# A change to a kernel

A Trainium2 kernel in raw Bass. Each change is traced through the code before it is run; then its result is given, and at the end why.

## The inputs

From the reference program:

~~~python
kernel_name = 'mk_sandwich_d1_jaxref_r4_8ac30d'
~~~

The reference program's inputs, by name, type and shape:

~~~text
L0_attn_x: float32 [4, 512, 512]
L0_attn_Wq: float32 [16, 32, 32]
L0_attn_Wdkv: float32 [16, 128, 32]
L0_attn_Wuk: float32 [16, 128, 32]
L0_attn_Wuv: float32 [16, 128, 32]
L0_attn_ln_g: float32 [16, 128]
L0_attn_ln_b: float32 [16, 128]
L0_attn_Wo_h: float32 [16, 32, 32]
L0_attn_Wo: float32 [512, 512]
L0_attn_bo: float32 [512]
L0_ffn_w_gate: int8 [512, 2048]
L0_ffn_w_up: int8 [512, 2048]
L0_ffn_w_down: int8 [2048, 512]
L0_ffn_s_gate: float32 [2048]
L0_ffn_s_up: float32 [2048]
L0_ffn_s_down: float32 [512]
~~~

## The kernel

This version passes the check below. Parts that the changes do not touch are left out, as marked.

~~~python
import math
from contextlib import ExitStack
import concourse.bass as bass
from concourse import mybir
P = 128
BATCH, SEQ, EMB = 4, 512, 512
HEADS, HD, LAT = 16, 32, 128
INTER = 2048
TOKENS = BATCH * SEQ
TILES = TOKENS // P
SEQ_TILES = SEQ // P
UNITS = BATCH * HEADS
GROUPS = EMB // P
GH = P // HD
ITILES = INTER // P
CHUNK = 512
CTILES = CHUNK // P
STACK = 3 * HD
EPS = 1e-5
QUADS = BATCH * GROUPS
# ... lines 21 to 36 stand in the diff
    if isinstance(value, int) and value <= 0:
        return
    eng.wait_ge(sem, value)
def wait_apart(eng, sem, value, tally):
# ... lines 41 to 49 left out
A_UNITS = [((a,), 3) for a in range(GH)] + [((a,), 2) for a in range(GH)] + [((0, 1), 1), ((2, 3), 1),
# ... lines 51 to 53 left out
B_AT, C_AT, EVAC_AT = 17, ((0, 23), (1, 30), (3, 30), (2, 30)), 32
# ... lines 55 to 57 left out
LEAD = 8
EARLY_LOW = 7
WARM = 8
MIX_AT = [113 + 11 * t for t in range(7)] + [186, 190, 193, 196, 199, 205, 209, 213, 217]
# ... lines 62 to 67 stand in the diff
def projection(slot, stages):
    step, at = divmod(slot + LEAD * ASLOTS, ASLOTS)
    for when, lag, fn in stages:
        if when == at and 0 <= step - lag < TILES:
# ... lines 72 to 74 left out
def mixing(slot, stages):
    for at, fn in stages:
        for t in range(TILES):
            if slot == MIX_AT[t] + (at if t < 7 else (at + 1) // 2):
                fn(t)
def feeding(slot, stages):
    for at, fn in stages:
        i, rest = divmod(slot - FEED_AT - at, 2)
        if rest == 0 and 0 <= i < ITILES:
            fn(i, i, i % 2)
def due(slot, at):
    n, rest = divmod(slot - at, ASLOTS)
    return n if rest == 0 and 0 <= n < QUADS else None
def block_kernel(nc, x, Wq, Wdkv, Wuk, Wuv, ln_g, ln_b, Wo_h, Wo, bo, w_gate, w_up, w_down,
                 s_gate, s_up, s_down, out):
    f32, f16, bf16 = mybir.dt.float32, mybir.dt.float16, mybir.dt.bfloat16
    ALU, ACT, AX = mybir.AluOpType, mybir.ActivationFunctionType, mybir.AxisListType
    ctx = ExitStack()
    with ctx:
        def sb(name, shape, dt):
            return ctx.enter_context(nc.sbuf_tensor(name, shape, dt))
        def sem(name):
            return ctx.enter_context(nc.semaphore(name))
        ident = sb("ident", [P, P], f32)
# ... lines 99 to 101 left out
        ones = sb("ones", [P, P], f32)
        halfneg = sb("halfneg", [P, 1], f32)
        vec = sb("vec", [P, 4 * HEADS], f32)
        sgate = sb("sgate", [P, ITILES], f32)
        sup = sb("sup", [P, ITILES], f32)
        kscale = sb("kscale", [P, 5], f32)
        keybiasT = sb("keybiasT", [P, GROUPS], f32)
        small = sb("small", [P, 4, 96], f32)
        scratch = sb("scratch", [P, 64], f32)
        p_nw = sb("p_nw", [P, 8, 2, HEADS], f32)
        rowmax = sb("rowmax", [P, 2, GH, SEQ_TILES], f32)
        NM = sb("NM", [P, 2, 2, GH * SEQ_TILES], f16)
        NMT = sb("NMT", [P, 2, HD], f16)
        Rc = sb("Rc", [P, SEQ // HD], f32)
# ... lines 116 to 127 stand in the diff
        SK = nc.dram_tensor("SK", (QUADS, P, 2, SEQ), f16).ap()
        NMD = nc.dram_tensor("NMD", (2, P, HD), f16).ap()
        def flat(t):
            names = "abcd"[:len(t.shape) - 1]
            return t[(slice(None),) * len(t.shape)].rearrange(f"p {' '.join(names)} -> p ({' '.join(names)})") \
                if len(names) > 1 else t[:, :]
        def carve(t, start, shape, dt=f32):
            n = math.prod(shape)
            words = n if dt == f32 else n // 2
            f = flat(t)
            v = f[:, start:start + words] if t.dtype == f32 else f[:, 2 * start:2 * (start + words)].bitcast(f32)
            v = v if dt == f32 else v.bitcast(dt)
            names = "abcd"[:len(shape)]
            return v.rearrange(f"p ({' '.join(names)}) -> p {' '.join(names)}",
                               **{k: s for k, s in zip(names[1:], shape[1:])}) if len(shape) > 1 else v
        wdkv_sb = carve(REG_P, 0, [EMB])
        wuk_sb = carve(REG_P, 512, [EMB])
        wuv_sb = carve(REG_P, 1024, [EMB])
        bdq = carve(REG_P, 1536, [GROUPS, P])
        bdo = carve(REG_P, 2048, [GROUPS, P])
        wo_nat = carve(REG_P, 2560, [GROUPS, EMB])
        bdqT = carve(REG_P, 4608, [GROUPS, P])
        bdoT = carve(REG_P, 5120, [GROUPS, P])
        wukT = carve(REG_P, 5632, [GROUPS, P])
        wuvT = carve(REG_P, 6144, [GROUPS, P])
# ... lines 153 to 159 stand in the diff
        p_ks = carve(REG_W, 2560, [2, 2, SEQ], f16)
        p_xsT = carve(REG_W, 3584, [2, GROUPS, SEQ])
        p_x = carve(REG_W, 8192, [4, EMB])
        p_ln = carve(REG_W, 10240, [4, EMB])
        prob = carve(REG_P, 0, [2, B_COUNT, 512])
        o_x = carve(REG_W, 8192, [2, EMB])
        o_y = carve(REG_W, 9216, [2, EMB])
# ... lines 167 to 180 stand in the diff
        def bank16(n):
            return PS[:, n, :].bitcast(f16)
        def diagonal(n, rows):
# ... lines 184 to 189 stand in the diff
            return STK[:, n % 3, 1, :, :]
        tally = sem("tally")
        consts_ready = sem("consts_ready")
# ... lines 193 to 200 left out
        setup_pe = sem("setup_pe")
        setup_dve = sem("setup_dve")
        setup_act = sem("setup_act")
# ... lines 204 to 221 left out
        p_xsT_ready = sem("p_xsT_ready")
# ... lines 223 to 241 left out
        c_done = sem("c_done")
        o_copied = sem("o_copied")
        s_T = sem("s_T")
# ... lines 245 to 250 stand in the diff
        o_y_chain = sem("o_y_chain")
        o_y_stats = sem("o_y_stats")
        o_y_rstd = sem("o_y_rstd")
# ... lines 254 to 263 left out
        o_x2T_done = sem("o_x2T_done")
        o_x2T_ready = sem("o_x2T_ready")
# ... lines 266 to 287 left out
        def gram_and_values(t):
            at = 4 if t < PAIRED else 6
# ... lines 290 to 365 left out
        def _(pool):
# ... lines 367 to 380 left out
            def x_low(t):
                pool.wait_ge(p_xhi_ready, t + 1)
                pool.tensor_tensor(p_xs[:, t % 2, :, 1, :], p_xT[:, t % 2, :, :], p_xs[:, t % 2, :, 0, :],
                                   ALU.subtract).then_inc(p_xlo_ready, 1)
            def inverse(t):
                pool.wait_ge(p_var_eps, t + 1)
                wait(pool, p_value_ready, t - 7)
                pool.tensor_tensor(p_nw[:, t % 8, 1, :], p_nw[:, t % 8, 0, :], halfneg[:, :].to_broadcast([P, HEADS]),
                                   ALU.pow).then_inc(p_inverse, 1)
            def scaled_x(t):
                pool.wait_ge(p_inverse, t + 1)
                pool.tensor_tensor(by_head(p_ln[:, t % 4, :]), by_head(p_ln[:, t % 4, :]), across(p_nw[:, t % 8, 1, :]),
                                   ALU.mult).then_inc(p_scaled, 1)
            def value(t):
                pool.wait_ge(p_value_raw, t + 1)
                pool.tensor_tensor(V[:, t, :, :], V[:, t, :, :], across(p_nw[:, t % 8, 1, :]), ALU.mult)\
# ... lines 397 to 405 left out
                    p, blocks = p.rearrange("p (i c) -> p i c", c=P)[:, 0:4:2, :], [[0, 2], [1, P]]
                pool.affine_select(out=p, in_=p, compare_op=ALU.is_ge, fill=0.0, base=0, pattern=blocks,
                                   channel_multiplier=-1).then_inc(b_ready, 1)
# ... lines 409 to 415 stand in the diff
                    for parity in range(2):
                        pool.wait_ge(k_stored[parity], 16 * QUADS // 2)
                        pool.wait_ge(x_stored[parity], 16 * TILES // 2)
                pool.dma_start(w_gu[:, m, k, :], (w_gate, w_up)[m][P * k:P * k + P, :]).then_inc(wgu_in, 16)
            def load_down():
                pool.wait_ge(c_done, QUADS)
                pool.wait_ge(b_done, B_COUNT * QUADS)
# ... lines 423 to 432 left out
            def x2_low(t):
                pool.wait_ge(o_hi_ready, t + 1)
                pool.tensor_tensor(o_parts[:, t % 2, 1, :], o_x2[:, t % 2, :], o_parts[:, t % 2, 0, :],
                                   ALU.subtract).then_inc(o_lo_ready, 1)
            def fused_low(n, i, u):
                pool.wait_ge(fhi_ready, n + (1 + PRIMED))
                pool.tensor_tensor(fused[:, 1, bass.ds(i, 1), :].rearrange("p a t -> p (a t)"), f_prod[:, u, :],
                                   fused[:, 0, bass.ds(i, 1), :].rearrange("p a t -> p (a t)"),
                                   ALU.subtract).then_inc(flo_ready, 1)
            x_scale(0)
            pool.wait_ge(p_rstd, 1)
            for n in range(3):
                wait(pool, stack_ones, n)
# ... lines 446 to 450 left out
            for slot in range(-LEAD * ASLOTS, SLOTS):
                n, k = divmod(slot - B_AT - 1, ASLOTS)
                if 0 <= n < QUADS and k < B_COUNT:
                    causal(n, k)
                projection(slot, [(3, -1, since(EARLY, x_scale)), (4, 2, since(EARLY_LOW, x_low)), (8, 2, inverse),
                                  (9, 2, scaled_x), (3, 6, since(SEQ_TILES, value))])
                if slot in (2, 5, 8, 11):
                    value((slot - 2) // 3)
# ... lines 459 to 464 stand in the diff
                    load_gate_up(GATE_UP_AT.index(slot))
                if slot == FEED_AT + 10:
                    load_down()
            def finish(c):
                for u in range(CTILES):
# ... lines 470 to 472 left out
                    pool.tensor_scalar(st[:, 8:9], st[:, 7:8], EPS, None, ALU.add).then_inc(y_pool, 1)
# ... lines 474 to 477 left out
                    pool.tensor_scalar(st[:, 10:11], st[:, 6:7], st[:, 9:10], -1.0, ALU.mult, ALU.mult)\
# ... lines 479 to 486 left out
        def _(act):
            def ln(t):
# ... lines 489 to 491 left out
                act.activation(p_ln[:, t % 4, :], p_x[:, t % 4, :], ACT.Identity,
                               scale=st[:, 9:10], bias=st[:, 10:11]).then_inc(p_ln_ready, 1)
            def xT(t):
                act.wait_ge(p_T_done, t + 1)
                wait(act, p_N_done, t - 1)
                wait(act, p_xlo_ready, t - 1)
                act.activation(p_xT[:, t % 2, :, :].rearrange("p g c -> p (g c)"), bank(6), ACT.Copy)\
                    .then_inc(p_xT_ready, 1)
            def x_high(t):
# ... lines 501 to 503 left out
                act.activation(p_xs[:, t % 2, :, 0, :], p_xT[:, t % 2, :, :], ACT.Copy).then_inc(p_xhi_ready, 1)
            def value_raw(t):
                act.wait_ge(p_N_done, t + 1)
                act.activation(V[:, t, :, :].rearrange("p (g a) d -> p g (a d)", g=GROUPS), gram_and_values(t)[:, 1, :, :],
                               ACT.Copy).then_inc(p_value_raw, 1)
            def scaled_xT(t):
                b, s = divmod(t, SEQ_TILES)
                act.wait_ge(p_sT_done, t + 1)
                wait(act, p_K_done, GROUPS * (b - 1))
                act.activation(p_xsT[:, b % 2, :, P * s:P * s + P], bank(7).rearrange("p (g c) -> p g c", c=P),
                               ACT.Copy).then_inc(p_xsT_ready, 1)
            def key_high(n):
                act.wait_ge(p_K_done, n + 1)
                if n == 0:
                    act.wait_ge(setup_dve, nth(SETUP_DVE, "keybias"))
                if n >= 2:
                    stored(act, k_stored, n - 2)
                act.activation(p_ks[:, n % 2, 0, :], bank(6), ACT.Identity,
# ... lines 522 to 528 stand in the diff
            def exps(n, k):
                v = B_COUNT * n + k
                act.wait_ge(b_done, v + 1)
                if v == 0:
                    act.wait_ge(setup_dve, nth(SETUP_DVE, "bounds"))
                wait(act, c_done, n - 1)
                act.activation(prob[:, n % 2, k, :], bank(2 + v % 2), ACT.Exp, scale=kscale[:, 2:3])\
# ... lines 536 to 542 stand in the diff
                act.activation(o_y[:, t % 2, :], o_y[:, t % 2, :], ACT.Identity,
                               scale=st[:, 9:10], bias=st[:, 10:11]).then_inc(o_y_ln, 1)
            def x2_high(t):
                act.wait_ge(o_x2_ready, t + 1)
                wait(act, o_x2T_done, t - 1)
                act.activation(o_parts[:, t % 2, 0, :], o_x2[:, t % 2, :], ACT.Copy).then_inc(o_hi_ready, 1)
            def x2_T(t):
                b, s = divmod(t, SEQ_TILES)
                act.wait_ge(o_x2T_done, t + 1)
                act.activation(x2T[:, GROUPS * b:GROUPS * b + GROUPS, s, :, :],
                               bank16(7).rearrange("p (h k c) -> p k h c", h=2, c=P), ACT.Copy).then_inc(o_x2T_ready, 1)
            def silu(n, i, u):
                act.wait_ge(gate_done, n + 1)
                act.wait_ge(fuse_ready, n + 1)
                act.activation(f_silu[:, u, :], bank(u), ACT.Silu, scale=sgate[:, bass.ds(i, 1)]).then_inc(silu_ready, 1)
            def fused_high(n, i, u):
                act.wait_ge(fuse_ready, n + (1 + PRIMED))
                act.activation(fused[:, 0, bass.ds(i, 1), :].rearrange("p a t -> p (a t)"),
                               f_prod[:, u, :], ACT.Copy).then_inc(fhi_ready, 1)
# ... lines 562 to 564 left out
            act.wait_ge(setup_dve, nth(SETUP_DVE, "bdzero"))
# ... lines 566 to 575 left out
            act.wait_ge(setup_pe, nth(SETUP_PE, "G"))
            for a in range(GH):
                rows = slice(HD * a, HD * a + HD)
                last = act.activation(GMN[rows, :, 0, rows], diagonal(4, rows), ACT.Copy, scale=1.0 / LAT)
            last.then_inc(setup_act, 1)
            act.wait_ge(setup_pe, nth(SETUP_PE, "N"))
            for a in range(GH // 2):
                rows = slice(HD * a, HD * a + HD)
                last = act.activation(GMN[rows, :, 2, rows], diagonal(7, rows), ACT.Copy)
            last.then_inc(setup_act, 1)
            x_high(0)
            act.activation(scratch[:, 60:61], ident[:, 0:1], ACT.Exp)
            for primed in (silu_ready, fhi_ready, y_ln):
                act.sem_inc(primed, PRIMED)
            for slot in range(-LEAD * ASLOTS, SLOTS):
                n = due(slot, EVAC_AT)
                if n is not None:
                    copied(n)
                n, k = divmod(slot - B_AT, ASLOTS)
                if 0 <= n < QUADS and k < B_COUNT:
                    exps(n, k)
                projection(slot, [(1, 0, since(1, ln)), (0, 7, key_high), (6, 2, value_raw), (8, 1, since(1, xT)),
                                  (9, 1, since(1, x_high)), (9, 3, scaled_xT)])
                k, rest = divmod(slot - WO_AT - 1, 2)
                if rest == 0 and 0 <= k < GROUPS:
# ... lines 601 to 606 stand in the diff
                feeding(slot, [(1, silu), (3, fused_high)])
            def finish(c):
                for u in range(CTILES):
                    st = small[:, u % 2, 64:]
                    act.wait_ge(y_rstd, c * CTILES + (u + 1))
                    act.activation(f_y[:, u % 2, :], f_y[:, u % 2, :], ACT.Identity,
                                   scale=st[:, 9:10], bias=st[:, 10:11]).then_inc(y_ln, 1)
# ... lines 614 to 623 left out
        def _(dve):
            links = [0]
            def link(ins):
                links[0] += 1
                ins.then_inc(setup_chain, 1)
                dve.wait_ge(setup_chain, links[0])
            def absolute(out, a):
                return dve.scalar_tensor_tensor(out, a, -1.0, a, ALU.mult, ALU.max)
# ... lines 632 to 649 left out
            def x_low(t):
                dve.wait_ge(p_xhi_ready, t + 1)
                dve.tensor_tensor(p_xs[:, t % 2, :, 1, :], bank(6).rearrange("p (g c) -> p g c", c=P),
                                  p_xs[:, t % 2, :, 0, :], ALU.subtract).then_inc(p_xlo_ready, 1)
            g, b = vec[:, 0:HEADS], vec[:, HEADS:2 * HEADS]
            dve.memset(ones[:, :], 1.0).then_inc(setup_dve, 1)
            dve.memset(bdo, 0.0)
            dve.memset(bdq, 0.0).then_inc(setup_dve, 1)
# ... lines 658 to 660 left out
            dve.wait_ge(setup_pe, nth(SETUP_PE, "mean"))
            dve.scalar_tensor_tensor(wc, bank(0), -1.0 / LAT, wdkv_sb, ALU.mult, ALU.add).then_inc(setup_dve, 1)
            x_shift(0)
            def copy_out(name, n, dst):
                dve.wait_ge(setup_pe, nth(SETUP_PE, name))
                dve.tensor_copy(dst, PS[:, n, 0:dst.shape[1]]).then_inc(setup_dve, 1)
# ... lines 667 to 669 left out
            copy_out("vecT", 5, vec[:, :])
            dve.wait_ge(setup_dve, nth(SETUP_DVE, "vecT"))
            absolute(scratch[:, 0:16], g)
            link(absolute(scratch[:, 16:32], b))
            link(dve.scalar_tensor_tensor(scratch[:, 32:48], scratch[:, 0:16], LATENT_MAX, scratch[:, 16:32],
                                          ALU.mult, ALU.add))
# ... lines 676 to 681 stand in the diff
            x_shift(1)
            dve.wait_ge(consts_ready, 10)
            dve.wait_ge(setup_pe, nth(SETUP_PE, "N"))
            for a in range(GH // 2, GH):
                rows = slice(HD * a, HD * a + HD)
                last = dve.tensor_copy(GMN[rows, :, 2, rows], diagonal(7, rows))
            last.then_inc(setup_dve, 1)
            for t in range(2, EARLY):
                statistics(t)
            def product(t):
                dve.wait_ge(p_G_done, t + 1)
                wait(dve, p_var_ready, t)
# ... lines 694 to 696 left out
            def variance(t):
                dve.wait_ge(p_prod_ready, t + 1)
                wait(dve, p_value_ready, t - 7)
                dve.tensor_reduce(p_nw[:, t % 8, 0, :], by_head(p_prod), AX.X, ALU.add).then_inc(p_var_ready, 1)
            def var_eps(t):
                dve.wait_ge(p_var_ready, t + 1)
                a = p_nw[:, t % 8, 0, :]
                dve.tensor_scalar(a, a, 0.0, EPS, ALU.max, ALU.add).then_inc(p_var_eps, 1)
# ... lines 705 to 712 left out
            def leftovers(t):
                if t == 0:
# ... lines 715 to 717 left out
                    dve.tensor_tensor(by_head(gA), by_head(bank(1)), across(g), ALU.mult).then_inc(setup_dve, 1)
                    dve.wait_ge(setup_pe, nth(SETUP_PE, "fuseT"))
                    dve.tensor_reduce(scratch[0:1, 17:18], bank(2)[0:1, 0:P], AX.X, ALU.max).then_inc(setup_dve, 1)
                if t == 1:
                    dve.wait_ge(setup_pe, nth(SETUP_PE, "keybound"))
# ... lines 723 to 725 left out
                    dve.tensor_scalar(kscale[:, 2:3], kscale[:, 0:1], 1.0 / math.sqrt(LAT), None, ALU.mult)\
                        .then_inc(setup_dve, 1)
                    dve.tensor_tensor(by_head(bA), by_head(bank(1)), across(b), ALU.mult).then_inc(setup_dve, 1)
                if t == 2:
                    dve.wait_ge(setup_pe, nth(SETUP_PE, "M"))
                    for a in range(GH):
                        rows = slice(HD * a, HD * a + HD)
                        last = dve.tensor_scalar(GMN[rows, :, 1, rows], diagonal(3, rows), kscale[rows, 1:2], None,
                                                 ALU.mult)
                    last.then_inc(setup_dve, 1)
                    dve.tensor_tensor(by_head(bU), by_head(bank(0)), across(b), ALU.mult).then_inc(setup_dve, 1)
                if t == 3:
                    dve.wait_ge(setup_pe, nth(SETUP_PE, "keybias"))
                    dve.tensor_scalar(keybiasT[:, :], PS[:, 1, 0:GROUPS], kscale[:, 1:2], None, ALU.mult)\
                        .then_inc(setup_dve, 1)
                    dve.wait_ge(setup_pe, nth(SETUP_PE, "fuseall"))
                    dve.tensor_scalar(scratch[:, 18:19], bank(2)[:, 0:1], 1e-30, RAW_BOUND ** 2 / FUSE_BOUND,
                                      ALU.max, ALU.mult).then_inc(setup_dve, 1)
# ... lines 744 to 749 stand in the diff
                    dve.tensor_scalar(sgate[:, :], vec[:, 32:48], 1.0 / X2_SCALE, None, ALU.mult)
# ... lines 751 to 756 stand in the diff
                w = (s + 1) * P
                dve.wait_ge(a_done, u + 1)
                if j == 0:
                    wait(dve, nm_chain, 2 * n - 2)
                dve.tensor_reduce(rowmax[:, n % 2, heads[0]:heads[-1] + 1, s],
                                  PS[:, u % 2, 0:len(heads) * w].rearrange("p (i c) -> p i c", c=w),
                                  AX.X, ALU.max).then_inc(a_read, 1)
            def negmax(n):
                top = rowmax[:, n % 2, :, :].rearrange("p a s -> p (a s)")
                dve.wait_ge(a_read, A_COUNT * (n + 1))
                wait(dve, nm_ready, n - 1)
                dve.tensor_scalar(NM[:, n % 2, 0, :], top, -1.0, None, ALU.mult).then_inc(nm_chain, 1)
                dve.wait_ge(nm_chain, 2 * n + 1)
                dve.scalar_tensor_tensor(NM[:, n % 2, 1, :], top, -1.0, NM[:, n % 2, 0, :],
                                         ALU.mult, ALU.subtract).then_inc(nm_chain, 1)
# ... lines 772 to 776 left out
            def sums_T(n):
                dve.wait_ge(c_done, n + 1)
                wait(dve, s_inverse, n)
                dve.transpose(T1[:, :], bank(5)).then_inc(s_T, 1)
            def sums_inverse(n):
                dve.wait_ge(s_T, n + 1)
                wait(dve, s_spread, n)
                dve.reciprocal(Rc[:, :], T1[:, :].rearrange("p (j c) -> p j c", c=HD)[:, :, 0]).then_inc(s_inverse, 1)
            def sums_spread(n):
                dve.wait_ge(s_inverse, n + 1)
                wait(dve, o_scaled, n)
                dve.transpose(RA[:, :].rearrange("p (j c) -> p j c", c=HD),
                              Rc[:, :].unsqueeze(2).to_broadcast([P, SEQ // HD, HD])).then_inc(s_spread, 1)
            def y(t):
                if t == 0:
# ... lines 792 to 798 stand in the diff
                dve.bn_stats(small[:, t % 4, 16:22], o_y[:, t % 2, :]).then_inc(o_y_chain, 1)
            def y_aggregate(t):
                dve.wait_ge(o_y_chain, 2 * t + 1)
                dve.bn_aggr(small[:, t % 4, 22:24], small[:, t % 4, 16:22]).then_inc(o_y_chain, 1)
            def y_var_eps(t):
                dve.wait_ge(o_y_chain, 2 * t + 2)
                dve.tensor_scalar(small[:, t % 4, 24:25], small[:, t % 4, 23:24], EPS, None, ALU.add)\
                    .then_inc(o_y_stats, 1)
            def y_mean_shift(t):
                st = small[:, t % 4, 16:]
                dve.wait_ge(o_y_rstd, t + 1)
                dve.tensor_scalar(st[:, 10:11], st[:, 6:7], st[:, 9:10], -1.0, ALU.mult, ALU.mult)\
                    .then_inc(o_y_shift, 1)
            def x1_sum(t):
                dve.wait_ge(o_x_in[t % 2], (t // 2 + 1) * 16)
                dve.wait_ge(o_y_ln, t + 1)
                dve.tensor_tensor(x1[:, t, :], o_y[:, t % 2, :], o_x[:, t % 2, :], ALU.add).then_inc(o_x1_raw, 1)
# ... lines 816 to 830 left out
            def x2(t):
                st = small[:, t % 4, 32:]
                dve.wait_ge(o_x1_shift, t + 1)
                wait(dve, o_lo_ready, t - 1)
                if t == 0:
                    dve.wait_ge(p_sT_done, TILES)
                dve.tensor_scalar(o_x2[:, t % 2, :], x1[:, t, :], st[:, 9:10],
                                  st[:, 10:11], ALU.mult, ALU.add).then_inc(o_x2_ready, 1)
            def fuse(n, i, u):
# ... lines 840 to 842 left out
                dve.scalar_tensor_tensor(f_prod[:, u, :], bank(2 + u), sup[:, bass.ds(i, 1)], f_silu[:, u, :],
                                         ALU.mult, ALU.mult).then_inc(fuse_ready, 1)
# ... lines 845 to 847 left out
            for slot in range(-LEAD * ASLOTS, SLOTS):
                n, j = divmod(slot, ASLOTS)
                if 0 <= n < QUADS:
                    maxima(n, j)
                    if j == A_COUNT - 1:
                        negmax(n)
                projection(slot, [(0, 0, since(2, x_shift)), (0, -1, since(EARLY, x_stats)),
                                  (1, -1, since(EARLY, x_aggregate)), (2, -1, since(EARLY, x_var_eps)), (1, 7, key_low), (5, 2, product),
# ... lines 856 to 861 stand in the diff
                        stage(n)
                mixing(slot, [(4, y), (4, y_bn), (4, y_aggregate), (4, y_var_eps), (6, y_mean_shift), (7, x1_sum),
                              (7, x1_bn), (8, x1_aggregate), (8, x1_var_eps), (10, x1_mean_shift), (10, x2)])
                feeding(slot, [(2, fuse)])
            def finish(c):
                def add_residual(u):
                    t = c * CTILES + u
                    dve.wait_ge(y_ln, t + (1 + PRIMED))
                    dve.tensor_tensor(f_out[:, u, :], f_y[:, u % 2, :],
                                      x1[:, bass.ds(t, 1), :].rearrange("p a e -> p (a e)"), ALU.add)\
# ... lines 872 to 894 left out
        def _(pe):
            def transposes(n, src):
                for g in range(GROUPS):
                    last = pe.transpose(PS[:, n, P * g:P * g + P], src(g), ident[:, :])
                last.then_inc(setup_pe, 1)
            def products(n, lhs, rhs):
                for g in range(GROUPS):
                    last = pe.matmul(PS[:, n, P * g:P * g + P], lhs(g), rhs(g), start=True, stop=True)
                last.then_inc(setup_pe, 1)
# ... lines 904 to 907 left out
            def xln_T(t):
                pe.wait_ge(p_ln_ready, t + 1)
                wait(pe, p_xT_ready, t)
                wait(pe, p_xlo_ready, min(t, EARLY_LOW))
                wait(pe, p_klo_ready, t - 5)
                if t > PAIRED:
                    pe.wait_ge(p_prod_ready, t)
                for g in range(GROUPS):
                    last = pe.transpose(PS[:, 6, P * g:P * g + P], p_ln[:, t % 4, P * g:P * g + P], ident[:, :])
                last.then_inc(p_T_done, 1)
            def gram_values(t):
                if t == 0:
                    pe.wait_ge(setup_dve, nth(SETUP_DVE, "N"))
                    pe.wait_ge(setup_act, nth(SETUP_ACT, "N"))
# ... lines 922 to 927 stand in the diff
                for m, done in ((0, p_G_done), (1, p_N_done)):
                    for g in range(GROUPS):
                        last = pe.matmul(gram_and_values(t)[:, m, g, :], p_xT[:, t % 2, g, :], GMN[:, g, 2 * m, :],
                                         start=True, stop=True)
                    last.then_inc(done, 1)
            def scaled_T(t):
                pe.wait_ge(p_scaled, t + 1)
                wait(pe, p_xsT_ready, t)
                if t == 5:
                    pe.wait_ge(setup_act, nth(SETUP_ACT, "woT3"))
                if t == 6:
                    pe.wait_ge(setup_act, nth(SETUP_ACT, "bo"))
                if PAIRED <= t + 1 < TILES:
                    pe.wait_ge(p_value_raw, t + 2)
                for g in range(GROUPS):
                    last = pe.transpose(PS[:, 7, P * g:P * g + P], p_ln[:, t % 4, P * g:P * g + P], ident[:, :])
                last.then_inc(p_sT_done, 1)
            def keys(n):
                b, g = divmod(n, GROUPS)
                if n == 0:
                    pe.wait_ge(setup_dve, nth(SETUP_DVE, "M"))
                pe.wait_ge(p_xsT_ready, SEQ_TILES * (b + 1))
                pe.wait_ge(p_xT_ready, min(n + 6, TILES))
                pe.wait_ge(p_xlo_ready, min(n + 6, EARLY_LOW))
                wait(pe, p_klo_ready, n)
                wait(pe, o_y_raw, n - 11)
                if PAIRED <= n + 4 < TILES:
                    pe.wait_ge(p_prod_ready, n + 5)
                pe.matmul(bank(6), GMN[:, g, 1, :], p_xsT[:, b % 2, g, :], start=True, stop=True).then_inc(p_K_done, 1)
            def leftovers(t):
                if t == 0:
                    pe.wait_ge(setup_dve, nth(SETUP_DVE, "bdqT"))
                    products(1, group_of(wukT), group_of(bdqT))
                    pe.transpose(bank(2)[0:1, 0:P], scratch[:, 16:17], ident[:, :]).then_inc(setup_pe, 1)
                if t == 1:
                    pe.wait_ge(setup_dve, nth(SETUP_DVE, "fusered"))
                    pe.matmul(bank(2), ones[:, :], absA, start=True, stop=True).then_inc(setup_pe, 1)
                    products(3, tile_of(wc), tile_of(gA))
                if t == 2:
                    pe.wait_ge(setup_dve, nth(SETUP_DVE, "bA"))
                    for g in range(GROUPS):
                        last = pe.matmul(PS[:, 1, g:g + 1], tile_of(bA)(g), ones[:, 0:1], start=True, stop=True)
                    last.then_inc(setup_pe, 1)
                    pe.matmul(bank(2)[:, 0:1], ones[0:1, :], scratch[0:1, 17:18], start=True, stop=True)\
                        .then_inc(setup_pe, 1)
# ... lines 973 to 978 stand in the diff
                    pe.wait_ge(p_xsT_ready, 5)
                else:
                    pe.wait_ge(setup_act, nth(SETUP_ACT, f"woT{k - 1}"))
                transposes(7, lambda g: wo_nat[:, g, P * k:P * k + P])
            def output_bias(i):
                if i == 0:
                    pe.wait_ge(p_xsT_ready, 6)
# ... lines 986 to 992 stand in the diff
                u = A_COUNT * n + j
# ... lines 994 to 1000 stand in the diff
                for i, a in enumerate(heads):
                    pe.matmul(PS[:, u % 2, w * i:w * i + w], q_stack(n)[0:STACK, a, P * s:P * s + P],
                              k_stack(n)[0:STACK, a, 0:w], start=(i == 0), stop=False)
# ... lines 1004 to 1006 left out
            def shifted(n, k):
                v = B_COUNT * n + k
                ps = bank(2 + v % 2)
                q, key = q_stack(n), k_stack(n)
                rows = slice(0, STACK + 2)
                if k == 0:
                    pe.wait_ge(nm_in[n % 3], 16 * (n // 3 + 1))
                    pe.wait_ge(stack_ones, 3)
                    pe.wait_ge(setup_dve, nth(SETUP_DVE, "fusebound"))
                wait(pe, b_exp, v - 1)
                if k < 4:
                    last = pe.matmul(ps, key[rows, k, 0:P], q[rows, k, :], start=True, stop=True)
                elif k < 8:
                    a = k - 4
                    pe.matmul(ps[:, 0:384], key[rows, a, P:2 * P], q[rows, a, P:SEQ], start=True, stop=False)
                    last = pe.matmul(ps[:, 384:512], key[rows, a, 3 * P:SEQ], q[rows, a, 3 * P:SEQ],
                                     start=False, stop=True)
                else:
                    for i in range(2):
                        a = 2 * (k - 8) + i
                        last = pe.matmul(ps[:, 256 * i:256 * i + 256], key[rows, a, 2 * P:3 * P],
                                         q[rows, a, 2 * P:SEQ], start=(i == 0), stop=(i == 1))
                last.then_inc(b_done, 1)
            def weighted(n, t):
                b, g = divmod(n, GROUPS)
                pe.wait_ge(b_ready, B_COUNT * n + P_READY[t])
                if t == 0:
                    pe.wait_ge(p_value_ready, SEQ_TILES * (b + 1))
                    pe.wait_ge(p_prod_ready, PAIRED)
                    pe.wait_ge(p_value_raw, PAIRED)
                    wait(pe, o_copied, n)
                    wait(pe, s_T, n)
# ... lines 1039 to 1058 stand in the diff
                pe.wait_ge(o_lo_ready, t + 1)
                wait(pe, o_x2T_ready, t)
                pe.wait_ge(p_xsT_ready, TILES)
                for part in range(2):
                    for k in range(GROUPS):
                        at = P * (part * GROUPS + k)
                        last = pe.transpose(bank16(7)[:, at:at + P], o_parts[:, t % 2, part, P * k:P * k + P],
                                            ident16[:, :])
                last.then_inc(o_x2T_done, 1)
            def hidden(m, n, i, u, c):
                pe.wait_ge((silu_ready, fuse_ready)[m], n + 1)
                for k in range(GROUPS):
                    for part in range(2):
                        last = pe.matmul(bank(2 * m + u).rearrange("p (s t) -> p s t", t=P),
# ... lines 1073 to 1075 left out
                last.then_inc((gate_done, up_done)[m], 1)
            def gate(n, i, u):
                if n == 0:
                    pe.wait_ge(wgu_in, 32 * GROUPS)
                    pe.wait_ge(o_x2T_ready, CTILES)
                    pe.wait_ge(a_read, A_COUNT * QUADS)
                    pe.wait_ge(b_exp, B_COUNT * (QUADS - 1))
# ... lines 1083 to 1087 left out
            def down(c, u):
                pe.wait_ge(y_read, c * CTILES + (u + 1))
                for i in range(ITILES):
                    if u == 0 and i in (0, ITILES - 2, ITILES - 1):
                        pe.wait_ge(flo_ready, c * ITILES + (max(i + 1, ITILES - 2) + PRIMED))
                    for part in range(2):
                        last = pe.matmul(bank(4 + u % 2), fused[:, part, i, P * u:P * u + P],
# ... lines 1095 to 1104 left out
            pe.transpose(PS[:, 5, 0:64], vec_rows[0:64, :], ident[0:64, 0:64]).then_inc(setup_pe, 1)
            pe.wait_ge(wuv_in, 16)
            transposes(2, tile_of(wuv_sb))
            pe.wait_ge(bdo_in, 16 * GH)
            transposes(7, group_of(bdo))
            xln_T(0)
            pe.wait_ge(setup_dve, nth(SETUP_DVE, "Wc"))
            pe.wait_ge(setup_act, nth(SETUP_ACT, "bdoT"))
# ... lines 1113 to 1116 left out
            pe.wait_ge(bdq_in, 16 * GH)
            transposes(3, group_of(bdq))
            pe.wait_ge(setup_dve, nth(SETUP_DVE, "gU"))
            products(7, tile_of(wc), tile_of(gU))
            pe.sem_inc(down_done, 1)
            for slot in range(-LEAD * ASLOTS, SLOTS):
                n, j = divmod(slot, ASLOTS)
                if 0 <= n < QUADS:
                    scores(n, j)
                projection(slot, [(3, 2, gram_values), (7, 1, since(1, xln_T)), (8, 3, scaled_T), (10, 6, keys), (10, 2, leftovers)])
                k, rest = divmod(slot - WO_AT, 2)
                if rest == 0 and 0 <= k < GROUPS:
# ... lines 1129 to 1134 stand in the diff
                for t, at in C_AT:
                    n = due(slot, at)
                    if n is not None:
                        weighted(n, t)
                mixing(slot, [(g, lambda t, g=g: project(t, g)) for g in range(GROUPS)] + [(14, x2_transposes)])
                feeding(slot, [(0, gate), (1, up)])
                u, rest = divmod(slot - DOWN_AT, 2)
                if rest == 0 and 0 <= u < CTILES:
                    if u == 0:
                        pe.wait_ge(wdn_in, 32)
                        pe.wait_ge(o_copied, QUADS)
                        pe.wait_ge(s_T, QUADS)
# ... lines 1147 to 1174 left out
~~~

## The check

Each version is built for the chip and then run in the instruction-level simulator with its race detector on. The run must end, and the outputs must be finite and agree with the reference within bounds. A version can fail by a data race, a semaphore race, a deadlock, NaN or inf, wrong values, a read of memory that it has not written, or a refusal by the build. The simulator fills memory that was never written with NaN and refuses most reads of bytes that still belong to an earlier tile.

## Change 1, to the kernel above

~~~diff
--- before.py
+++ after.py
@@ -21,16 +21,20 @@
 ASLOTS = 11
 X2_SCALE = 2048.0
 KEY_BOUND = 256.0
+VALUE_BOUND = 16384.0
+WO_BOUND = 16384.0
 LATENT_MAX = 11.5
 FUSE_BOUND = 32000.0
 RAW_BOUND = 2.0 ** 16
 NEG = -1e30
 EARLY = 3
 SETUP_PE = ["mean", "vecT", "wuvT", "bdoT", "U", "G", "wukT", "bdqT", "N", "A", "fuseT",
-            "keybound", "M", "keybias", "fuseall", "vb", "woT0", "woT1", "woT2", "woT3", "bo"]
-SETUP_DVE = ["ones", "bdzero", "Wc", "vecT", "gU", "fusemax", "N", "wukT", "bdqT", "absA", "gA", "fusered",
-             "bounds", "bA", "M", "bU", "keybias", "fusebound", "vb"]
-SETUP_ACT = ["wuvT", "bdoT", "G", "N", "woT0", "woT1", "woT2", "woT3", "bo"]
+            "keybound", "M", "keybias", "fuseall", "vb", "valuebound", "woT0", "woT1", "woT2", "woT3", "bo",
+            "wopeakT", "wopeakall"]
+SETUP_DVE = ["ones", "bdzero", "Wc", "vecT", "gU", "absU", "fusemax", "N", "wukT", "bdqT", "absA", "gA", "fusered",
+             "bounds", "bA", "M", "bU", "keybias", "fusebound", "vb", "valuebound", "wopeak", "wopeakred", "woscale",
+             "wolow0", "wolow1", "wolow2", "wolow3"]
+SETUP_ACT = ["wuvT", "bdoT", "G", "N", "woT0", "woT1", "woT2", "woT3", "bo", "wohigh0", "wohigh1", "wohigh2", "wohigh3"]
 def nth(order, name):
     return order.index(name) + 1
 def wait(eng, sem, value):
@@ -62,6 +66,7 @@
 GATE_UP_AT = [163 + 3 * n for n in range(2 * GROUPS)]
 FEED_AT = 191
 WO_AT, BO_AT = 0, 11
+PEAK_AT, PEAK_ROW_AT, PEAK_ALL_AT, SPLIT_AT = 15, 55, 66, 70
 DOWN_AT = FEED_AT + 2 * ITILES
 SLOTS = DOWN_AT + 8
 PAIRED = 8
@@ -116,12 +121,15 @@
         T1 = sb("T1", [P, SEQ], f32)
         RA = sb("RA", [P, SEQ], f32)
         GMN = sb("GMN", [P, GROUPS, 3, P], f32)
-        WoT = sb("WoT", [P, GROUPS, EMB], f32)
+        WoT = sb("WoT", [P, 2, GROUPS, EMB], f16)
+        O32 = sb("O32", [P, SEQ], f32)
+        wsum = sb("wsum", [P, HD], f32)
+        unscale = sb("unscale", [P, 4], f32)
         bo_all = sb("bo_all", [P, EMB], f32)
         sdown = sb("sdown", [P, EMB], f32)
         REG_W = sb("REG_W", [P, 3 * GROUPS * INTER], f16)
         V = sb("V", [P, TILES, HEADS, HD], f32)
-        OT = sb("OT", [P, QUADS, SEQ], f32)
+        OT = sb("OT", [P, QUADS, SEQ_TILES, 2, P], f16)
         STK = sb("STK", [P, 3, 2, GH, SEQ], f16)
         REG_P = sb("REG_P", [P, 2 * B_COUNT * 512], f32)
         SX = nc.dram_tensor("SX", (BATCH, P, 2 * GROUPS, SEQ), f16).ap()
@@ -153,7 +161,8 @@
         wc = carve(REG_P, 6656, [EMB])
         vb_sb = carve(REG_P, 7168, [GROUPS, P])
         vec_rows = carve(REG_P, 7680, [P])
-        gA, bA, absA, gU, bU = (carve(OT, EMB * n, [EMB]) for n in range(5))
+        gA, bA, absA, gU, bU, absU = (carve(OT, EMB * n, [EMB]) for n in range(6))
+        wo_f32 = carve(OT, 12 * EMB, [GROUPS, EMB])
         p_prod = carve(REG_W, 0, [EMB])
         p_xT = carve(REG_W, 512, [2, GROUPS, P])
         p_xs = carve(REG_W, 1536, [2, 2 * GROUPS, P], f16).rearrange("p b (g h) c -> p b g h c", h=2)
@@ -167,14 +176,14 @@
         o_x2 = carve(REG_W, 10240, [2, EMB])
         o_parts = carve(REG_W, 11264, [2, 2, EMB], f16)
         x1 = carve(V, 0, [TILES, EMB])
-        x2T = flat(OT).bitcast(f16).rearrange("p (q s h c) -> p q s h c", s=SEQ_TILES, h=2, c=P)
+        x2T = flat(OT).rearrange("p (q s h c) -> p q s h c", s=SEQ_TILES, h=2, c=P)
         w_gu = REG_W[:, 0:2 * GROUPS * INTER].rearrange("p (m k n) -> p m k n", m=2, k=GROUPS)
         fused = carve(REG_P, 0, [2, ITILES, CHUNK], f16)
         f_silu = carve(STK, 2048, [2, CHUNK])
         f_prod = carve(STK, 0, [2, CHUNK])
         f_y = carve(STK, 1024, [2, EMB])
         w_dn = [carve(t, at, [ITILES // 2, EMB], f16) for t, at in ((REG_P, 8192), (STK, 3072))]
-        f_out = WoT[:, :, :]
+        f_out = carve(WoT, 0, [GROUPS, EMB])
         PS = ctx.enter_context(nc.psum_tensor("PS", [P, 8, 512], f32))
         def bank(n):
             return PS[:, n, :]
@@ -184,6 +193,8 @@
             return PS[rows, n, :].rearrange("p (g c) -> p g c", c=P)[:, :, rows]
         def by_head(ap):
             return ap.rearrange("p (h c) -> p h c", c=HD)
+        def by_tile(ap):
+            return ap[:, :].rearrange("p (s c) -> p s c", c=P)
         def q_stack(n):
             return STK[:, n % 3, 0, :, :]
         def k_stack(n):
@@ -245,6 +256,8 @@
         s_inverse = sem("s_inverse")
         s_spread = sem("s_spread")
         o_scaled = sem("o_scaled")
+        o_high = sem("o_high")
+        o_low = sem("o_low")
         o_x_in = [sem(f"o_x_in{n}") for n in range(2)]
         o_proj_done = sem("o_proj_done")
         o_y_raw = sem("o_y_raw")
@@ -409,7 +422,10 @@
             def scaled(n):
                 pool.wait_ge(o_copied, n + 1)
                 pool.wait_ge(s_spread, n + 1)
-                pool.tensor_tensor(OT[:, n, :], OT[:, n, :], RA[:, :], ALU.mult).then_inc(o_scaled, 1)
+                pool.tensor_tensor(O32[:, :], O32[:, :], RA[:, :], ALU.mult).then_inc(o_scaled, 1)
+            def outputs_low(n):
+                pool.wait_ge(o_high, n + 1)
+                pool.tensor_tensor(OT[:, n, :, 1, :], by_tile(O32), OT[:, n, :, 0, :], ALU.subtract).then_inc(o_low, 1)
             def load_gate_up(n):
                 m, k = divmod(n, GROUPS)
                 if n == 0:
@@ -459,6 +475,9 @@
                 n = due(slot, EVAC_AT + 3)
                 if n is not None:
                     scaled(n)
+                n = due(slot, EVAC_AT + 5)
+                if n is not None:
+                    outputs_low(n)
                 mixing(slot, [(5, y_scale), (9, x1_scale), (12, x2_low)])
                 feeding(slot, [(4, fused_low)])
                 if slot in GATE_UP_AT:
@@ -522,7 +541,10 @@
                                bias=keybiasT[:, n % GROUPS:n % GROUPS + 1]).then_inc(p_khi_ready, 1)
             def output_weights(k):
                 act.wait_ge(setup_pe, nth(SETUP_PE, f"woT{k}"))
-                act.activation(WoT[:, k, :], bank(7), ACT.Copy).then_inc(setup_act, 1)
+                act.activation(wo_f32[:, k, :], bank(7), ACT.Copy).then_inc(setup_act, 1)
+            def output_weights_high(k):
+                act.wait_ge(setup_dve, nth(SETUP_DVE, "woscale"))
+                act.activation(WoT[:, 0, k, :], wo_f32[:, k, :], ACT.Copy, scale=unscale[:, 2:3]).then_inc(setup_act, 1)
             def output_bias():
                 act.wait_ge(setup_pe, nth(SETUP_PE, "bo"))
                 act.activation(bo_all[:, :], bank(7), ACT.Copy).then_inc(setup_act, 1)
@@ -536,7 +558,11 @@
                     .then_inc(b_exp, 1)
             def copied(n):
                 act.wait_ge(c_done, n + 1)
-                act.activation(OT[:, n, :], bank(4), ACT.Copy).then_inc(o_copied, 1)
+                wait(act, o_low, n)
+                act.activation(O32[:, :], bank(4), ACT.Copy).then_inc(o_copied, 1)
+            def outputs_high(n):
+                act.wait_ge(o_scaled, n + 1)
+                act.activation(OT[:, n, :, 0, :], by_tile(O32), ACT.Copy).then_inc(o_high, 1)
             def y_norm(t):
                 st = small[:, t % 4, 16:]
                 act.wait_ge(o_y_shift, t + 1)
@@ -601,6 +627,12 @@
                     output_weights(k)
                 if slot == BO_AT + GROUPS + 1:
                     output_bias()
+                n = due(slot, EVAC_AT + 4)
+                if n is not None:
+                    outputs_high(n)
+                k, rest = divmod(slot - SPLIT_AT, ASLOTS)
+                if rest == 0 and 0 <= k < GROUPS:
+                    output_weights_high(k)
                 mixing(slot, [(6, y_norm), (11, x2_high), (15, x2_T)])
                 if slot == FEED_AT + 3:
                     act.wait_ge(c_done, QUADS)
@@ -676,6 +708,8 @@
             statistics(1)
             dve.wait_ge(setup_pe, nth(SETUP_PE, "U"))
             dve.tensor_tensor(by_head(gU), by_head(bank(0)), across(g), ALU.mult).then_inc(setup_dve, 1)
+            dve.wait_ge(setup_dve, nth(SETUP_DVE, "gU"))
+            absolute(absU, gU).then_inc(setup_dve, 1)
             link(dve.tensor_tensor(scratch[:, 0:16], vec[:, 32:48], vec[:, 48:64], ALU.mult))
             link(absolute(scratch[:, 0:16], scratch[:, 0:16]))
             dve.tensor_reduce(scratch[:, 16:17], scratch[:, 0:16], AX.X, ALU.max).then_inc(setup_dve, 1)
@@ -744,6 +778,11 @@
                 if t == 4:
                     dve.wait_ge(setup_pe, nth(SETUP_PE, "vb"))
                     dve.tensor_copy(vb_sb.rearrange("p g c -> p (g c)"), bank(0)).then_inc(setup_dve, 1)
+                    dve.wait_ge(setup_pe, nth(SETUP_PE, "valuebound"))
+                    link(dve.tensor_reduce(unscale[:, 0:1], bank(3), AX.X, ALU.max))
+                    link(dve.tensor_scalar(unscale[:, 0:1], unscale[:, 0:1], 1e-30, LATENT_MAX / VALUE_BOUND,
+                                           ALU.max, ALU.mult))
+                    dve.tensor_scalar(wsum[:, :], ones[:, 0:HD], unscale[:, 0:1], None, ALU.mult).then_inc(setup_dve, 1)
                 if t == 7:
                     dve.wait_ge(setup_dve, nth(SETUP_DVE, "fusebound"))
                     link(dve.reciprocal(scratch[:, 19:20], scratch[:, 18:19]))
@@ -751,6 +790,26 @@
                     dve.tensor_scalar(sup[:, :], vec[:, 48:64], scratch[:, 19:20], 1.0 / X2_SCALE, ALU.mult, ALU.mult)
                     dve.wait_ge(rows_in, 32)
                     dve.tensor_scalar(sdown[:, :], sdown[:, :], scratch[:, 18:19], None, ALU.mult)
+            def output_weight_peak(k, low):
+                dve.wait_ge(setup_act, nth(SETUP_ACT, f"woT{k}"))
+                at = 24 + k if low else 20 + k
+                dve.tensor_reduce(scratch[:, at:at + 1], wo_f32[:, k, :], AX.X, ALU.min if low else ALU.max)
+            def output_weight_peaks():
+                link(dve.scalar_tensor_tensor(scratch[:, 28:32], scratch[:, 24:28], -1.0, scratch[:, 20:24],
+                                              ALU.mult, ALU.max))
+                dve.tensor_reduce(scratch[:, 32:33], scratch[:, 28:32], AX.X, ALU.max).then_inc(setup_dve, 1)
+            def output_weight_peak_row():
+                dve.wait_ge(setup_pe, nth(SETUP_PE, "wopeakT"))
+                dve.tensor_reduce(scratch[0:1, 33:34], bank(7)[0:1, 0:P], AX.X, ALU.max).then_inc(setup_dve, 1)
+            def output_weight_scale():
+                dve.wait_ge(setup_pe, nth(SETUP_PE, "wopeakall"))
+                link(dve.tensor_scalar(unscale[:, 1:2], bank(7)[:, 0:1], 1e-30, 1.0 / WO_BOUND, ALU.max, ALU.mult))
+                dve.tensor_scalar(unscale[:, 3:4], unscale[:, 0:1], unscale[:, 1:2], None, ALU.mult)
+                dve.reciprocal(unscale[:, 2:3], unscale[:, 1:2]).then_inc(setup_dve, 1)
+            def output_weights_low(k):
+                dve.wait_ge(setup_act, nth(SETUP_ACT, f"wohigh{k}"))
+                dve.scalar_tensor_tensor(WoT[:, 1, k, :], wo_f32[:, k, :], unscale[:, 2:3], WoT[:, 0, k, :],
+                                         ALU.mult, ALU.subtract).then_inc(setup_dve, 1)
             def maxima(n, j):
                 u = A_COUNT * n + j
                 heads, s = A_UNITS[j]
@@ -792,7 +851,7 @@
                     dve.wait_ge(p_ln_ready, TILES)
                 dve.wait_ge(o_proj_done, t + 1)
                 wait(dve, o_x1_raw, t - 1)
-                dve.tensor_tensor(o_y[:, t % 2, :], bank(6), bo_all[:, :], ALU.add)\
+                dve.scalar_tensor_tensor(o_y[:, t % 2, :], bank(6), unscale[:, 3:4], bo_all[:, :], ALU.mult, ALU.add)\
                     .then_inc(o_y_raw, 1)
             def y_bn(t):
                 dve.wait_ge(o_y_raw, t + 1)
@@ -856,6 +915,19 @@
                                   (6, 2, variance), (6, 2, var_eps)])
                 projection(slot, [(7, 3, leftovers), (7, 2, query_weights),
                                   (8, 1, lambda t: x_low(t) if t < EARLY_LOW else None)])
+                for low, at in ((False, PEAK_AT), (True, PEAK_AT + 3)):
+                    k, rest = divmod(slot - at, ASLOTS)
+                    if rest == 0 and 0 <= k < GROUPS:
+                        output_weight_peak(k, low)
+                if slot == PEAK_ROW_AT - 1:
+                    output_weight_peaks()
+                if slot == PEAK_ROW_AT + 1:
+                    output_weight_peak_row()
+                if slot == PEAK_ALL_AT + 1:
+                    output_weight_scale()
+                k, rest = divmod(slot - SPLIT_AT - 1, ASLOTS)
+                if rest == 0 and 0 <= k < GROUPS:
+                    output_weights_low(k)
                 for at, stage in ((0, sums_T), (1, sums_inverse), (2, sums_spread)):
                     n = due(slot, EVAC_AT + at)
                     if n is not None:
@@ -922,6 +994,10 @@
                 pe.wait_ge(p_xT_ready, t + 1)
                 wait(pe, p_prod_ready, t)
                 wait(pe, p_value_raw, t)
+                if t == 11:
+                    pe.wait_ge(setup_dve, nth(SETUP_DVE, "wopeakred"))
+                if t == 12:
+                    pe.wait_ge(setup_dve, nth(SETUP_DVE, "woscale"))
                 if t >= PAIRED:
                     pe.wait_ge(p_xsT_ready, t - 1)
                     pe.wait_ge(p_klo_ready, t - 4)
@@ -973,6 +1049,7 @@
                 if t == 3:
                     pe.wait_ge(setup_dve, nth(SETUP_DVE, "bU"))
                     products(0, tile_of(bU), lambda g: ones[:, :])
+                    pe.matmul(bank(3), ones[:, :], absU, start=True, stop=True).then_inc(setup_pe, 1)
             def output_weights(k):
                 if k == 0:
                     pe.wait_ge(wo_in, 16)
@@ -986,7 +1063,7 @@
                     pe.wait_ge(rows_in, 32)
                     last = pe.matmul(bank(7), ones[0:1, :], bo_all[0:1, :], start=True, stop=False)
                 else:
-                    last = pe.matmul(bank(7), vb_sb[:, i - 1, :], WoT[:, i - 1, :], start=False, stop=(i == GROUPS))
+                    last = pe.matmul(bank(7), vb_sb[:, i - 1, :], wo_f32[:, i - 1, :], start=False, stop=(i == GROUPS))
                 if i == GROUPS:
                     last.then_inc(setup_pe, 1)
             def scores(n, j):
@@ -994,7 +1071,7 @@
                 heads, s = A_UNITS[j]
                 w = (s + 1) * P
                 if u == 0:
-                    pe.wait_ge(setup_dve, nth(SETUP_DVE, "vb"))
+                    pe.wait_ge(setup_dve, nth(SETUP_DVE, "valuebound"))
                 if j == 0:
                     pe.wait_ge(stack_in[n % 3], 96 * (n // 3 + 1))
                 wait(pe, a_read, u - 1)
@@ -1039,20 +1116,32 @@
                 for part in range(2):
                     for a in range(GH):
                         k, at, w = P_AT[t](a)
-                        stationary = V[:, SEQ_TILES * b + t, GH * g + a, :] if part == 0 else ones[:, 0:HD]
+                        stationary = V[:, SEQ_TILES * b + t, GH * g + a, :] if part == 0 else wsum[:, :]
                         last = pe.matmul(PS[HD * a:HD * a + HD, 4 + part, SEQ - w:SEQ], stationary,
                                          prob[:, n % 2, k, at:at + w], start=(t == 0), stop=(t == 2))
                 if t == C_AT[-1][0]:
                     last.then_inc(c_done, 1)
+            def output_weight_peak_row():
+                pe.wait_ge(setup_dve, nth(SETUP_DVE, "wopeak"))
+                pe.wait_ge(p_xsT_ready, 10)
+                pe.transpose(bank(7)[0:1, 0:P], scratch[:, 32:33], ident[:, :]).then_inc(setup_pe, 1)
+            def output_weight_peak_all():
+                pe.wait_ge(setup_dve, nth(SETUP_DVE, "wopeakred"))
+                pe.wait_ge(p_xsT_ready, 11)
+                pe.matmul(bank(7)[:, 0:1], ones[0:1, :], scratch[0:1, 33:34], start=True, stop=True).then_inc(setup_pe, 1)
             def project(t, g):
                 b, s = divmod(t, SEQ_TILES)
+                if t == 0 and g == 0:
+                    pe.wait_ge(setup_act, nth(SETUP_ACT, "wohigh3"))
+                    pe.wait_ge(setup_dve, nth(SETUP_DVE, "wolow3"))
                 if g == 0:
-                    pe.wait_ge(o_scaled, GROUPS * (b + 1))
+                    pe.wait_ge(o_low, GROUPS * (b + 1))
                     wait(pe, o_y_raw, t)
                     pe.wait_ge(p_klo_ready, min(t + 12, QUADS))
                     pe.wait_ge(p_prod_ready, TILES)
-                last = pe.matmul(bank(6), OT[:, GROUPS * b + g, P * s:P * s + P], WoT[:, g, :],
-                                 start=(g == 0), stop=(g == GROUPS - 1))
+                for i, (part, weights) in enumerate(((0, 0), (0, 1), (1, 0))):
+                    last = pe.matmul(bank(6), OT[:, GROUPS * b + g, s, part, :], WoT[:, weights, g, :],
+                                     start=(g == 0 and i == 0), stop=(g == GROUPS - 1 and i == 2))
                 if g == GROUPS - 1:
                     last.then_inc(o_proj_done, 1)
             def x2_transposes(t):
@@ -1129,6 +1218,10 @@
                     output_weights(k)
                 if 0 <= slot - BO_AT <= GROUPS:
                     output_bias(slot - BO_AT)
+                if slot == PEAK_ROW_AT:
+                    output_weight_peak_row()
+                if slot == PEAK_ALL_AT:
+                    output_weight_peak_all()
                 n, k = divmod(slot - B_AT, ASLOTS)
                 if 0 <= n < QUADS and k < B_COUNT:
                     shifted(n, k)
~~~

### Trace

1. Hunks in order.
- Constants: adds VALUE_BOUND and WO_BOUND, new names in SETUP_PE, SETUP_DVE and SETUP_ACT, and slots PEAK_AT 15, PEAK_ROW_AT 55, PEAK_ALL_AT 66, SPLIT_AT 70.
- Buffers: WoT and OT become f16 pairs. O32, wsum and unscale are new. absU and wo_f32 are carved from OT, and x2T and f_out are re-carved.
- Semaphores: o_high, o_low.
- Pool: `scaled` works on O32, and `outputs_low` is new.
- ACT: `output_weights` writes wo_f32. `output_weights_high` and `outputs_high` are new, and `copied` writes O32.
- DVE: absU, valuebound (bank 3), weight peaks, row and scale (bank 7), `output_weights_low`, and a scaled `y`.
- PE: absU matmul into bank 3, two peak instructions into bank 7, wsum as stationary, and three-term `project`. gram_values gets waits at t 11 and 12, and scores waits for "valuebound".

2. Space, in bytes per partition. REG_W 49152, V 32768, OT 16·4·2·128·2 = 32768, STK 24576 and REG_P 40960 (B_COUNT 10) give 180224. T1, RA and O32 add 6144, GMN 6144, WoT 8192, bo_all and sdown 4096, ident and ones 1024: 205824. The small printed tensors, wsum (128) and unscale (16) included, add 3832: 209656. Usable is about 212992. Lines 99 to 101 are left out; ident16 would be 256. Margin is about 3 KiB, so the tensors fit.

3. Carves. OT has 16384 f16 elements, 8192 words. absU takes words 2560 to 3071, and wo_f32 takes 6144 to 8191, exactly to the end. f_out takes 2048 words, all of WoT. `flat` of the five-dimensional OT uses four names, which "abcd" supplies. x2T's (q s h c) order is OT's own shape, so x2_T(t) overwrites exactly the tile that project(t) read.

4. SETUP order against increments. DVE: the gU increment, then `absolute(absU, gU)` behind a wait on gU, then fusemax. leftovers(4) gives vb, valuebound. Then wopeak at slot 54, wopeakred 56, woscale 67, and wolow at 71, 82, 93, 104. PE: vb then valuebound in leftovers(3), woT at slots 0 to 6, bo at 15, wopeakT 55, wopeakall 66. ACT: woT at 1 to 7, bo at 16, wohigh at 70, 81, 92, 103. All three match the lists.

5. Bank 3. Can the absU matmul overwrite M before DVE reads it? leftovers(3) first waits "bU", which DVE increments after "M", whose instructions read `diagonal(3, rows)`. It also covers absU. DVE reads bank 3 in leftovers(4), at slot 77+7−88 = −4. The next writer is shifted with v = 1 at slot 18. PE has waited "valuebound" at u == 0 by then, and that increment follows the reduce through `link`. Closed, and wsum is ready for `weighted` by the same wait.

6. Bank 7 at slot 55. Earlier users are gram_values(10) at slot 47, read by value_raw(10), and scaled_T(9) at slot 52, which waits `p_value_raw, t + 2` = 11. The peak transpose waits `p_xsT_ready, 10`, so scaled_xT(9) has evacuated. DVE reads at slot 56, and gram_values(11) at PE slot 58 waits "wopeakred". At slot 66: value_raw(11) was waited for by scaled_T(10), and `p_xsT_ready, 11` covers its evacuation. DVE reads at 67 and gram_values(12) at 69 waits "woscale", whose reciprocal follows the linked read. keys touches bank 6 only. Closed.

7. Do these waits make a cycle? PE 55 needs DVE 54 and ACT 53; DVE 56 needs PE 55; PE 58 needs DVE 56. PE 66 needs DVE 56 and ACT 64; DVE 67 needs PE 66; PE 69 needs DVE 67; ACT 70 needs DVE 67; DVE 71 needs ACT 70. Every edge points to an earlier slot.

8. Same-engine read after write. The peak reduces carry no increment, yet `output_weight_peaks` reads scratch[:, 20:28]. The Trainium skill's Vector page warns that the DRAIN does not protect such a read. The last peak is low k = 3 at slot 18+33 = 51. Slot 54 is j = 10 of n = 4. negmax(4) is traced before the peaks and waits `a_read, A_COUNT * (n + 1)`, met by DVE's own maxima(4, 10), which was issued after slot 51. VectorE is a strict FIFO, so the reduces are finished. The later chain uses `link`. unscale[:, 3:4] is written at slot 67 and followed by the woscale reciprocal; wolow at 71 waits an ACT increment that itself needed woscale, so y at slot 117 is covered. Columns 20 to 33 do not meet columns 18 and 19, which stay live for sdown and sup.

9. O32 rotation. `copied(n)` waits c_done n+1 and o_low n. Pool `scaled` waits o_copied and s_spread. `outputs_high` waits o_scaled n+1, and `outputs_low` waits o_high n+1. Slots for n = 0 are 32, 35, 36, 37, then copied(1) at 43. For n = 7: 109, 112, 113, 114. For n = 15: 197, 200, 201, 202. Each reader of O32 is finished before the next overwrite.

10. project waits `o_low, GROUPS * (b + 1)`. t = 0 at slot 113 needs 4, reached at 70. t = 4 at 157 needs 8, reached at 114. t = 12 at 205 needs 16, reached at 202. WoT is guarded by wohigh3 and wolow3, at 103 and 104. Exactly one start (g 0, i 0) and one stop (g 3, i 2) bracket twelve matmuls into bank 6.

11. Old contents under OT. gA to absU lie in quads 0 to 5, last read by PE in leftovers(3), slot −23; outputs_high(0) comes at slot 36 through later PE and DVE events. wo_f32 lies in quads 12 to 15. PE reads it in output_bias at slots 12 to 15, DVE last at 104. outputs_high(12) at slot 168 waits o_scaled, which waited s_spread(12), a later DVE instruction. Is wo_f32 written before output_bias reads it? `p_xsT_ready, 6` implies scaled_T(5), which waited "woT3". Closed.

12. Values. V is at most LATENT_MAX times a column sum of |gU|, so u0 = 11.5·bound/16384 keeps V/u0 below the f16 maximum. wsum = u0 makes the denominator u0·sum, giving O/u0. Weights are divided by u1 = peak/16384. `y` multiplies by unscale 3 = u0·u1 and adds bo_all, built from unscaled wo_f32. The dropped low·low term is about 2^-22 relative. Signs and factors agree.

13. Operands. Pool touches SBUF only. Both project operands are f16. The one-row transpose and K = 1 matmul have the shapes of the existing fuse ones. ACT.Copy with a [P, 1] scale is new beside the Copy with an immediate scale; the Trainium skill gives ACTIVATE a scale as a [128,1] pointer operand and names no exception for Copy. A small doubt stays about the builder.

14. Weighing. No ordering gap, cycle or wrong factor was found. The riskiest new access is the borrowing of bank 7 at slots 55 and 66, closed by `p_xsT_ready` 10 and 11 in front and by gram_values waiting "wopeakred" and "woscale" behind. The forecast is a pass.

Verdict before the run: it passes the check (chance of passing: 87 in 100).

### Result

The version passed the check. It also gave the right result on a Trainium2 chip.

## Why change 1 passed

A near version failed with a data race:

~~~text
RaceCondition: Single-core race (core 0)
WRITE(OT) without proper synchronization with prior op READ(OT) which is PE instruction #1856, but this WRITE is only synchronized with PE instructions through #1846.
Prior Instruction I-6950 :  PE Matmult out=[dt.float32@PS_set+3072:[[4096, 128], [1, 512]]] in=[dt.float16@WoT_set+3584:[[4096, 128], [1, 512]], dt.float16@OT_set+11648:[[16384, 128], [1, 128]]] start_tensor_calc=False stop_tensor_calc=False tile_size=(128, 128) tile_position=(0, 0) 
[cut]
~~~

From that version to this one:

~~~diff
--- before.py
+++ after.py
@@ -130,5 +130,5 @@
         REG_W = sb("REG_W", [P, 3 * GROUPS * INTER], f16)
         V = sb("V", [P, TILES, HEADS, HD], f32)
-        OT = sb("OT", [P, QUADS, 2, SEQ], f16)
+        OT = sb("OT", [P, QUADS, SEQ_TILES, 2, P], f16)
         STK = sb("STK", [P, 3, 2, GH, SEQ], f16)
         REG_P = sb("REG_P", [P, 2 * B_COUNT * 512], f32)
@@ -194,4 +194,6 @@
         def by_head(ap):
             return ap.rearrange("p (h c) -> p h c", c=HD)
+        def by_tile(ap):
+            return ap[:, :].rearrange("p (s c) -> p s c", c=P)
         def q_stack(n):
             return STK[:, n % 3, 0, :, :]
@@ -424,5 +426,5 @@
             def outputs_low(n):
                 pool.wait_ge(o_high, n + 1)
-                pool.tensor_tensor(OT[:, n, 1, :], O32[:, :], OT[:, n, 0, :], ALU.subtract).then_inc(o_low, 1)
+                pool.tensor_tensor(OT[:, n, :, 1, :], by_tile(O32), OT[:, n, :, 0, :], ALU.subtract).then_inc(o_low, 1)
             def load_gate_up(n):
                 m, k = divmod(n, GROUPS)
@@ -561,5 +563,5 @@
             def outputs_high(n):
                 act.wait_ge(o_scaled, n + 1)
-                act.activation(OT[:, n, 0, :], O32[:, :], ACT.Copy).then_inc(o_high, 1)
+                act.activation(OT[:, n, :, 0, :], by_tile(O32), ACT.Copy).then_inc(o_high, 1)
             def y_norm(t):
                 st = small[:, t % 4, 16:]
@@ -1139,5 +1141,5 @@
                     pe.wait_ge(p_prod_ready, TILES)
                 for i, (part, weights) in enumerate(((0, 0), (0, 1), (1, 0))):
-                    last = pe.matmul(bank(6), OT[:, GROUPS * b + g, part, P * s:P * s + P], WoT[:, weights, g, :],
+                    last = pe.matmul(bank(6), OT[:, GROUPS * b + g, s, part, :], WoT[:, weights, g, :],
                                      start=(g == 0 and i == 0), stop=(g == GROUPS - 1 and i == 2))
                 if g == GROUPS - 1:
~~~

The weak place is the reuse of `OT` by `x2T`. `x2_T(t)` writes quads `4b` to `4b+3` at f16 offsets 256s to 256s+255. `OT` is now `[P, QUADS, SEQ_TILES, 2, P]`, and `project(t)` reads exactly those offsets. The chain `o_proj_done`, `y`, through `o_lo_ready`, `x2_transposes`, `o_x2T_done` puts the write after those reads. The old f32 `OT` used the same 256 f16 places per tile.

The near version had `[P, QUADS, 2, SEQ]`. Its message reads `OT_set+11648` = 11·1024 + 384 with `WoT_set+3584`: quad 11, high part, s = 3, low weights of g = 3, thus `project(11, 3)`. The writer is not named; likely it is `x2_T(9)`, whose s = 1 range 256 to 511 contains 384. It waits for `x2_transposes(9)`, slot 200, while `project(11, 3)` is issued in slot 201, so nothing orders the two. By the printed slots, `x2_T(1)` (139) also precedes `project(3)` (146 to 149) there, overwriting high tile 3; what that does to the values was not run. The deciding rule comes from the code: each x2 tile must lie only on bytes whose reads its wait covers. The message confirms the gap.

The trace in hindsight. Step 3 decided it: "x2_T(t) overwrites exactly the tile that project(t) read". It did not quote the waits that order the write, and step 14 named bank 7 as the riskiest access instead. Step 2 counts right: the small printed tensors, `wsum` and `unscale` included, come to 3832, so the total is 209656 and about 3,200 bytes remain before the left-out tensors. Step 2 leaned on left-out lines 99 to 101, however, and step 8 took A_COUNT as 11, whose defining line is left out. The pass settles that the space suffices and that `ACT.Copy` accepts `scale=unscale[:, 2:3]`; the chip run gave the right result too.

To carry over. When a buffer whose bytes are later overwritten tile by tile through another view gets a new layout, compute both views' offsets for one tile and check that the writer's wait covers every read of those bytes, later tiles included.
